# A change to a kernel

A Trainium2 kernel in raw Bass. Each change is traced through the code before it is run; then its result is given, and at the end why.

## The inputs

The reference program's inputs, by name, type and shape:

~~~text
x: float32 [32, 64, 128]
ctx_1024: float32 [32, 64, 128]
mask_1x1xSxS2_fk1: float32 [1, 1, 64, 64]
L0_attn_W_in: float32 [128, 2320]
L0_attn_conv_w: float32 [256, 4]
L0_attn_conv_b: float32 [256]
L0_attn_delta_param: float32 [16]
L0_attn_W_gate: float32 [128, 256]
L0_attn_norm_w: float32 [256]
L0_attn_W_out: float32 [256, 128]
L0_xattn_Wq: float32 [128, 128]
L0_xattn_bq: float32 [128]
L0_xattn_Wk: float32 [128, 128]
L0_xattn_bk: float32 [128]
L0_xattn_Wv: float32 [128, 128]
L0_xattn_bv: float32 [128]
L0_xattn_Wo: float32 [128, 128]
L0_xattn_bo: float32 [128]
L0_ffn_w_gate: float32 [16, 128]
L0_ffn_w1_e: float32 [16, 64, 128]
L0_ffn_w3_e: float32 [16, 64, 128]
L0_ffn_w2_e: float32 [16, 128, 64]
L0_ffn_w1_s: float32 [128, 128]
L0_ffn_w3_s: float32 [128, 128]
L0_ffn_w2_s: float32 [128, 128]
L1_attn_w_qkv: float32 [128, 384]
L1_attn_w_out: float32 [128, 128]
L1_attn_b_out: float32 [128]
L1_xattn_Wq: float32 [128, 128]
L1_xattn_Wkv: float32 [128, 256]
L1_xattn_Wout: float32 [128, 128]
L1_xattn_bout: float32 [128]
L1_ffn_proj_w: float32 [8, 128]
L1_ffn_proj_b: float32 [8]
L1_ffn_expert_bias: float32 [8]
L1_ffn_fc1_w: float32 [8, 256, 128]
L1_ffn_fc1_b: float32 [8, 256]
L1_ffn_fc2_w: float32 [8, 128, 256]
L1_ffn_fc2_b: float32 [8, 128]
L1_ffn_sh1_w: float32 [512, 128]
L1_ffn_sh1_b: float32 [512]
L1_ffn_sh2_w: float32 [128, 512]
L1_ffn_sh2_b: float32 [128]
~~~

## The kernel

This version passes the check below. Parts that the changes do not touch are left out, as marked.

~~~python
from contextlib import ExitStack
import concourse.bass as bass
from concourse import mybir
F32 = mybir.dt.float32
BF16 = mybir.dt.bfloat16
I32 = mybir.dt.int32
ALU = mybir.AluOpType
ACT = mybir.ActivationFunctionType
AX = mybir.AxisListType.X
P = 128
SEQ = 64
TOKENS = 2048
CHUNK = 512
NCH = TOKENS // CHUNK
TILES = CHUNK // P
# ... lines 16 to 20 left out
def build(nc, dram, out, where_c, where_w):
    with ExitStack() as ctx:
        _program(nc, ctx, dram, out, where_c, where_w)
def _program(nc, ctx, dram, out, where_c, where_w):
    def sb(name, shape, dt=F32):
        return ctx.enter_context(nc.sbuf_tensor("sb_" + name, shape, dt))
    def sem(name):
        return ctx.enter_context(nc.semaphore(name))
    bank = [ctx.enter_context(nc.psum_tensor(f"bank{k}", [P, 512], F32)) for k in range(8)]
# ... lines 30 to 36 stand in the diff
        return const_sb[:, a:a + n]
    def const_bf(name):
        return const(name).bitcast(BF16)
    def w(stage, name):
        a, n = where_w[stage][name]
        a -= 0 if stage else skip0
        return w_sb[stage][:, a:a + n]
    ident, centre, mean = const("ident"), const("centre"), const("mean")
    xs = sb("xs", [P, CHUNK])
# ... lines 46 to 49 left out
    s_x0 = sem("first_x_loaded")
# ... lines 51 to 62 left out
    s_xs = sem("x_copied")
    def wait(eng, s, value):
        if isinstance(value, int) and value <= 0:
            return
        eng.wait_ge(s, value + 1 if any(s is one_ahead for one_ahead in (s_x, s_lnv, s_cen, s_t1, s_zt)) else value)
    def settled(eng):
        eng.wait_ge(s_const, 16)
    def cols(c):
        return xT[:, bass.ts(c, CHUNK)] if isinstance(c, int) else xT[:, bass.ds(c * CHUNK, CHUNK)]
# ... lines 72 to 77 left out
    def norm_pe_var(pe, t):
        wait(pe, s_sq, t + 1)
        pe.matmul(bank[7][:], mean, sq[:], start=True, stop=True).then_inc(s_var, 1)
    def norm_act_square(act, t, centred=None):
        if centred is None:
            wait(act, s_resid, t + 1)
            act.activation(sq[:], resid[:], ACT.Square).then_inc(s_sq, 1)
        else:
            wait(act, s_cen, t + 1)
            act.activation(sq[:], centred, ACT.Square).then_inc(s_sq, 1)
    def norm_act_rstd(act, t, load=True):
# ... lines 89 to 91 left out
        act.activation(lnv[:], bank[7][:], ACT.Ln, bias=eps_ln[:]).then_inc(s_lnv, 1)
        wait(act, s_lnv, t + 1)
        wait(act, s_x, t)
        act.activation(rstd[:], lnv[:], ACT.Exp, scale=-0.5).then_inc(s_rstd, 1)
    def norm_dve_scale(dve, t, c, centred=None):
        wait(dve, s_rstd, t + 1)
        settled(dve)
        dve.tensor_tensor(cols(c), resid[:] if centred is None else centred, rstd[:], ALU.mult).then_inc(s_x, 1)
    def nothing(part):
# ... lines 101 to 104 left out
    def is_first(c):
        return isinstance(c, int) and c == 0
    def is_last(c):
        return isinstance(c, int) and c == NCH - 1
    def run(eng, fronts, pres, tails, opening):
# ... lines 110 to 117 stand in the diff
    after_prep = sb("centring", [P, 41])
    bcol, bcen, wmean = after_prep[:, 0:4], after_prep[:, 4:8], after_prep[:, 8:41]
# ... lines 120 to 122 left out
    to_centre = [(1, "wo", 0, 1), (2, "w2", 0, 9), (3, "wo", 0, 1), (4, "wo", 0, 1), (5, "s2", 0, 4), (5, "f2", 0, 8),
# ... lines 124 to 127 left out
    def fold_mean(n):
        at = sum(t[3] for t in to_centre[:n])
        return wmean[:, at:at + to_centre[n][3]]
    eps_ln = sb("eps_ln", [P, 1])
    eps_rms = sb("eps_rms", [P, 1])
# ... lines 133 to 136 left out
    def carve(start):
        at = [start]
        def take(n):
            at[0] += n
            assert at[0] <= 24624, at[0]
            return arena[:, at[0] - n:at[0]]
        return take
# ... lines 144 to 153 stand in the diff
    xcv = take(2 * SEQS * (SEQ + 3)).rearrange("p (m b t) -> p m b t", m=2, b=SEQS)
# ... lines 155 to 164 stand in the diff
    dtz = sb("dtz", [P, NH, NH])
    dta = sb("dta", [P, NH, NH])
# ... lines 167 to 178 stand in the diff
    s_zero = sem("zeros_set")
    s_v, s_vev = sem("v_ready"), sem("v_copied")
    s_xp, s_xcv = sem("x_projected"), sem("x_padded")
    s_cv, s_th, s_si = sem("taps_done"), sem("tanh_done"), sem("silu_done")
    s_gp, s_gt = sem("gate_projected"), sem("gate_tanh")
    s_tr, s_xbd = sem("x_transposed"), sem("x_by_batch")
    s_R, s_l, s_L = sem("decay_operand"), sem("decay_exponent"), sem("decay_exp")
    s_g, s_m, s_y = sem("g_ready"), sem("m_ready"), sem("y_ready")
    s_yg, s_ysq = sem("y_gated"), sem("y_squared")
    s_ss, s_po, s_rl, s_rms, s_t1 = (sem("y_square_sums"), sem("mixer_projected"), sem("rms_log"), sem("rms_ready"),
                                     sem("mixer_scaled"))
    def seqs(ap, b):
# ... lines 191 to 198 stand in the diff
    qg = take(4 * CHUNK).rearrange("p (g n) -> p g n", g=4)
# ... lines 200 to 206 left out
    qb, kb, bo1, mneg = sb("qb", [P, 4]), sb("kb", [P, 4]), sb("bo1", [P, 1]), sb("mneg", [P, SEQ])
# ... lines 208 to 216 left out
    take = carve(12000)
# ... lines 218 to 238 left out
    take = carve(0)
# ... lines 240 to 254 left out
                                                sem("window_inverse"), sem("window_weights"), sem("window_added"))
# ... lines 256 to 258 left out
    s_hs_read, s_wl, s_wb = sem("head_sums_read"), sem("window_log_sum"), sem("window_bounds")
    take = carve(6700)
# ... lines 261 to 263 left out
    take = carve(11840)
# ... lines 265 to 301 left out
    take = carve(0)
# ... lines 303 to 305 left out
    take = carve(6700)
# ... lines 307 to 352 left out
    SCALE_AT = {(2, 13): 0, (3, 5): 1, (3, 13): 2}
# ... lines 354 to 363 stand in the diff
        sync.dma_start(ctxT[:], dram["ctx"]).then_inc(s_ctx, 16)
        for n in range(1, STAGES):
            sync.dma_start(w_sb[n][:], dram[f"w{n}"]).then_inc(s_w[n], 16)
        for c in range(NCH):
            wait(sync, s_x, NCH * (STAGES - 1) + c + 1)
            done = NORM_ORDER[c]
            sync.dma_start(out[:, bass.ts(done, CHUNK)], xT[:, bass.ts(done, CHUNK)]).then_inc(s_out, 16)
        sync.wait_ge(s_out, 16 * NCH)
    @block.gpsimd
    def _(pool):
        def centre_weights():
            for n, (stage, name, first, many) in enumerate(to_centre):
                pool.wait_ge(s_wsum, n + 1)
                v, m = fold_tiles(stage, name, first, many), fold_mean(n)
                pool.tensor_scalar(m, m, -1.0 / 128, None, ALU.mult).then_inc(s_fold, 1)
# ... lines 379 to 385 stand in the diff
        def front0(c, hook, nxt):
            if not is_first(c):
                hook(0)
            for k in range(TILES):
                wait(pool, s_l, 8 * c + 2 * k - 2)
                a = la[:, 4 * c + k, :] if isinstance(c, int) else la[:, bass.ds(4 * c + k, 1), :].rearrange("p a h -> p (a h)")
                settled(pool)
                pool.tensor_tensor(decay[k % 2], a.unsqueeze(2).to_broadcast([P, NH, SEQ]),
                                   const("upto").unsqueeze(1).to_broadcast([P, NH, SEQ]), ALU.mult).then_inc(s_R, 1)
            if is_first(c):
                centre_weights()
        def tail0(c, part):
# ... lines 398 to 406 stand in the diff
                pool.wait_ge(s_y, TILES * NCH)
# ... lines 408 to 414 left out
        def pre3(c, piece):
            if piece == 4:
                wait(pool, s_wi, c + 1)
                pool.tensor_tensor(winv3, winv3, in_ab, ALU.mult).then_inc(s_wb, 1)
                wait(pool, s_wb, c + 1)
# ... lines 420 to 438 left out
        def stage4():
            pool.wait_ge(s_const, 16)
            for h in range(HALVES):
# ... lines 442 to 444 left out
                for j in range(4):
                    pool.tensor_tensor(qx4[:, half_rows(h), j, :], q,
                                       const("inner")[:, j:j + 1].unsqueeze(2).to_broadcast([P, 4, SEQ]), ALU.mult).then_inc(s_qx4, 1)
        setup_pool()
        run(pool, [front0, front1, front2, front3], [no_pre, no_pre, no_pre, pre3], [tail0, tail1, tail2, tail3], nothing)
        stage4()
    @block.scalar
    def _(act):
# ... lines 453 to 462 stand in the diff
            act.activation(la[:], bank[6][:, 0:256].rearrange("p (i h) -> p i h", i=NH), ACT.Abs).then_inc(s_dte, 1)
            act.wait_ge(s_dte, 2)
            act.activation(dtl[:], dta[:], ACT.Exp, scale=-1.0).then_inc(s_dte, 1)
# ... lines 466 to 493 stand in the diff
                wait(act, s_si, 2 * c)
                act.activation(th[:, m], xh[:, m], ACT.Tanh).then_inc(s_th, 1)
# ... lines 496 to 512 stand in the diff
                act.activation(Ls[u % 2].rearrange("p h t -> p (h t)"), bank[2 + u % 2][:], ACT.Exp).then_inc(s_L, 1)
# ... lines 514 to 526 stand in the diff
                norm_act_square(act, c, bank[6][:])
            if part == 2:
                norm_act_rstd(act, c, load=False)
        def pre1(c, piece):
            if piece == 0:
                wait(act, s_s, 8 * c)
                wait(act, s_kp, c + 1)
                for j in range(4):
                    act.activation(kx[:, :, j, :], bank[2][:].rearrange("p (b t) -> p b t", b=SEQS), ACT.Identity,
                                   scale=const("inner")[:, j:j + 1], bias=kb[:, j:j + 1]).then_inc(s_kx, 1)
            if piece == 1:
                wait(act, s_pv, 4 * c)
                for q, bk in enumerate((5, 0)):
                    wait(act, s_vp, 2 * c + q + 1)
                    for h2 in range(2):
                        for i in range(2):
                            r, o = slice(64 * h2, 64 * h2 + 64), 16 * i + 8 * h2
                            act.activation(vx[r, 4 * q:4 * q + 4, i, :, o:o + 8],
                                           bank[bk][r, :].rearrange("p (b g r) -> p b g r", b=4, g=4)[:, :, :, o:o + 8],
                                           ACT.Copy).then_inc(s_vx, 1)
        def front1(c, hook, nxt):
            if is_first(c):
                act.wait_ge(s_p1, 3)
                act.wait_ge(s_y, TILES * NCH)
# ... lines 551 to 554 left out
            def inverse(k):
                wait(act, s_pv, 4 * c + k + 1)
                wait(act, s_o, 4 * c + k - 1)
                act.activation(rden[k % 2], bank[1][:, P:2 * P], ACT.Ln).then_inc(s_dl, 1)
                wait(act, s_dl, 4 * c + k + 1)
                act.activation(rden[k % 2], rden[k % 2], ACT.Exp, scale=-1.0).then_inc(s_rd, 1)
            for i in range(8 + 2):
                if i >= 5 and i % 2 == 1:
                    inverse((i - 5) // 2)
                if i >= 2:
# ... lines 565 to 568 left out
                    act.activation(probT[k % 2][:, 2 * (u % 2):2 * (u % 2) + 2].rearrange("p g i n -> p (g i n)"),
                                   bank[0 if u % 2 else 5][:], ACT.Copy).then_inc(s_pt, 1)
# ... lines 571 to 587 left out
        def pre2(c, piece):
            if piece == 0:
                wait(act, s_lg, c + 1)
                wait(act, s_rc, R_OPS * c)
                act.activation(rt[:].rearrange("p k e -> p (k e)"), bank[4][:, 0:64], ACT.Tanh, scale=0.5).then_inc(s_rt, 1)
            if piece == 1:
                wait(act, s_ctp, c + 1)
                wait(act, s_cb, 8 * c)
                act.activation(combT[0:48, 0:CHUNK], bank[4][0:48, :].bitcast(BF16)[:, 0:CHUNK], ACT.Copy).then_inc(s_ct, 1)
# ... lines 597 to 626 left out
        def pre3(c, piece):
            if piece == 0:
                for n, dst in enumerate((lq, lk[:, :, 2:2 + SEQ])):
# ... lines 630 to 632 left out
                    act.activation(dst, src, ACT.Copy, scale=128.0 ** -0.5 if n == 0 else 1.0).then_inc(s_c3, 1)
# ... lines 634 to 648 left out
            if piece == 4:
                wait(act, s_ws, 2 * c + 2)
                wait(act, s_wn, c)
                act.activation(winv3, wden, ACT.Ln).then_inc(s_wl, 1)
                wait(act, s_wl, c + 1)
                act.activation(winv3, winv3, ACT.Exp, scale=-1.0).then_inc(s_wi, 1)
# ... lines 655 to 678 left out
        def k_copy4(h):
            wait(act, s_k4, h + 1)
            wait(act, s_t4, 4 * (2 * h - 4))
            act.activation(k4[h % 3], bank[4][:].rearrange("p (b t) -> p b t", b=4), ACT.Copy).then_inc(s_kx4, 1)
# ... lines 683 to 688 left out
        def v_by_head4(h):
            wait(act, s_v4, h + 1)
            wait(act, s_pv4, 2 * h - 2)
            for j in range(4):
                act.activation(vx4[:, half_rows(h), j, :, 8 * j:8 * j + 8],
                               bank[4][:].rearrange("p (b g r) -> p b g r", b=4, g=4)[:, :, :, 8 * j:8 * j + 8],
                               ACT.Copy).then_inc(s_vx4, 1)
# ... lines 696 to 701 left out
        def maxima_copy4(k):
            wait(act, s_tm4, k + 1)
            wait(act, s_t4, 4 * k - 4)
            act.activation(maxT4[k % 2], turned4, ACT.Copy).then_inc(s_mt4, 1)
# ... lines 706 to 737 left out
        def shared5(c, hook):
# ... lines 739 to 742 left out
            for n in range(4):
                wait(act, s_sf1, 4 * c + n + 1)
                wait(act, s_sf2, 4 * c + n - 3)
                act.activation(act5[n], bank[n][:], ACT.Gelu, bias=w(5, "sb1")[:, n:n + 1]).then_inc(s_sge, 1)
                if c == 0 and n == 0:
# ... lines 748 to 751 left out
                    act.activation(sg5, zt, ACT.Tanh, scale=0.5).then_inc(s_th5, 1)
        def gelu_ahead5(m):
            wait(act, s_f1, m + 1)
            wait(act, s_fd, m - 7)
            act.activation(gelu_ahead[m % 8], up_bank(0, m)[:], ACT.Gelu, bias=w(5, "b1")[:, m % 16:m % 16 + 1]).then_inc(s_ge, 1)
        def out_ahead5(q):
            wait(act, s_fd, 2 * q + 2)
            act.activation(out5[q], bank[6 + q % 2][:], ACT.Copy).then_inc(s_eo, 1)
        def gelu_up5(c, i):
            wait(act, s_f1, 16 * c + i + 1)
            wait(act, s_h5, 16 * (c - AHEAD) + i - 3)
            act.activation(act5[i % 4], up_bank(c, i)[:], ACT.Gelu, bias=w(5, "b1")[:, i:i + 1]).then_inc(s_ge, 1)
# ... lines 764 to 799 left out
    def _(dve):
        def setup_dve():
            dve.memset(eps_ln[:], LN_EPS).then_inc(s_eps, 1)
            dve.memset(eps_rms[:], RMS_EPS).then_inc(s_eps, 1)
# ... lines 804 to 806 left out
            dve.wait_ge(s_const, 16)
# ... lines 808 to 817 stand in the diff
            dt = bank[6][:, 0:256].rearrange("p (i h) -> p i h", i=NH)
            dve.tensor_tensor(dtz[:], dt, w(0, "delta").unsqueeze(1).to_broadcast([P, NH, NH]), ALU.add).then_inc(s_dtc, 1)
# ... lines 820 to 822 left out
            dve.wait_ge(s_dtc, 3)
# ... lines 824 to 832 stand in the diff
            for i in range(8):
                m, k = i % 2, (3, 0, 1, 2)[i // 2]
                x = xcv[:, m, :, k:k + SEQ]
# ... lines 836 to 844 left out
            for m in range(2):
                wait(dve, s_th, 2 * c + m + 1)
                wait(dve, s_tr, 2 * c)
                dve.scalar_tensor_tensor(out=xa[:, m].rearrange("p k n -> p (k n)"),
# ... lines 849 to 862 stand in the diff
                wait(dve, s_L, 8 * c + u + 1)
                wait(dve, s_y, 4 * c + k - 1)
# ... lines 865 to 872 stand in the diff
                    dve.tensor_reduce(fold_mean(u), fold_tiles(stage, name, first, many), AX, ALU.add).then_inc(s_wsum, 1)
            if is_first(c):
                dve.wait_ge(s_bv, 1)
                dve.wait_ge(s_w[5], 16)
# ... lines 877 to 882 stand in the diff
                dve.tensor_copy(bcen, bank[7][:, 4:8]).then_inc(s_bcp, 1)
        def tail0(c, part):
            if part == 0:
# ... lines 886 to 888 left out
                dve.tensor_tensor(resid[:], bank[7][:], rms_r, ALU.mult).then_inc(s_t1, 1)
                wait(dve, s_t1, c + 1)
                settled(dve)
                dve.tensor_tensor(resid[:], resid[:], cols(c), ALU.add).then_inc(s_resid, 1)
            if part == 1:
                norm_dve_scale(dve, c, c, bank[6][:])
        def pre1(c, piece):
            if piece == 0:
# ... lines 897 to 899 left out
                dve.tensor_copy(cdup, ctx_c.rearrange("p (b t) -> p b t", b=SEQS).unsqueeze(2)
                                .to_broadcast([P, SEQS, 2, SEQ])).then_inc(s_cd, 1)
# ... lines 902 to 907 left out
        def front1(c, hook, nxt):
            if is_first(c):
# ... lines 910 to 912 left out
                dve.tensor_tensor(qb[:], const("group"), w(1, "bq").to_broadcast([P, 4]), ALU.mult).then_inc(s_p1, 1)
                dve.tensor_tensor(kb[:], const("inner"), w(1, "bk").to_broadcast([P, 4]), ALU.mult).then_inc(s_p1, 1)
                dve.tensor_scalar(mneg[:], w(1, "mask"), -1000000000.0, None, ALU.mult).then_inc(s_p1, 1)
                dve.wait_ge(s_p1, 3)
                dve.wait_ge(s_y, TILES * NCH)
# ... lines 918 to 920 left out
            def masked(u):
                wait(dve, s_s, 8 * c + u + 1)
                wait(dve, s_tp, 8 * c + u - 2)
                dve.tensor_tensor(prob[u % 3].rearrange("p (h t) -> p h t", h=8),
                                  bank[2 + u % 3][:].rearrange("p (h t) -> p h t", h=8),
                                  mneg[:].unsqueeze(1).to_broadcast([P, 8, SEQ]), ALU.add).then_inc(s_ms, 1)
# ... lines 927 to 929 left out
            def less_max(u):
                wait(dve, s_mx, 8 * c + u + 1)
                s = prob[u % 3].rearrange("p (h t) -> p h t", h=8)
                dve.tensor_tensor(s, s, rowmax[u % 3][:].unsqueeze(2).to_broadcast([P, 8, SEQ]), ALU.subtract).then_inc(s_sb, 1)
# ... lines 934 to 1470 left out
        stage5(stage4(run(dve, [front0, front1, front2, front3], [no_pre, pre1, pre2, pre3], [tail0, tail1, tail2, tail3], opening4)))
# ... lines 1472 to 1484 stand in the diff
            pe.wait_ge(s_w[0], 16)
            for i in range(NH):
                mm = pe.matmul(bank[6][:, i * NH:(i + 1) * NH], xT[:, i * P:(i + 1) * P], w(0, "w_dt"),
# ... lines 1488 to 1510 stand in the diff
            if is_first(c):
# ... lines 1512 to 1526 stand in the diff
            def l_g(k):
                wait(pe, s_R, 4 * c + k + 1)
                for half in range(2):
                    u = 2 * k + half
                    if k == 0:
                        wait(pe, s_gt, 2 * c + 1 + half)
                    else:
                        wait(pe, s_L, 8 * c + u - 1)
                    pe.matmul(bank[2 + half][:].rearrange("p (h t) -> p h t", h=8), ident_bf,
                              const_bf("acausal").unsqueeze(1).to_broadcast([P, 8, SEQ]), start=True, stop=False)
# ... lines 1537 to 1564 stand in the diff
                if k:
                    y(k - 1)
            if is_first(c):
                pe.wait_ge(s_fold, 2)
                pe.wait_ge(s_dtc, 4)
                pe.matmul(bank[7][:, 0:1], w(1, "wo"), w(1, "bv"), start=True, stop=True).then_inc(s_bv, 1)
            y(TILES - 1)
            if is_first(c):
                pe.wait_ge(s_bcol, 4)
# ... lines 1574 to 1590 stand in the diff
            if part == 2:
                norm_pe_var(pe, c)
        def pre1(c, piece):
            if piece == 0:
                ctx_c = ctxT[:, bass.ts(c, CHUNK)] if isinstance(c, int) else ctxT[:, bass.ds(c * CHUNK, CHUNK)]
                wait(pe, s_ms, 8 * c - 2)
                wait(pe, s_x, c + 1)
                pe.matmul(bank[4][:], w(1, "wq"), cols(c), start=True, stop=True).then_inc(s_qp, 1)
# ... lines 1599 to 1608 left out
        def front1(c, hook, nxt):
            if is_first(c):
                pe.wait_ge(s_yg, 2 * NCH)
                pe.wait_ge(s_L, 8 * NCH)
                pe.wait_ge(s_m, 8 * NCH)
# ... lines 1614 to 1672 left out
        def tail1(c, part):
            t = NCH + c
            if part == 0:
                wait(pe, s_o, 4 * c + 4)
                wait(pe, s_lnv, t)
                pe.matmul(bank[7][:], w(1, "wo"), attn, start=True, stop=True).then_inc(s_po1, 1)
            if part == 2:
# ... lines 1680 to 1686 stand in the diff
                mm.then_inc(s_lg, 1)
            if piece == 1:
# ... lines 1689 to 1691 left out
                for k in range(TILES):
# ... lines 1693 to 1695 left out
        def front2(c, hook, nxt):
            if is_first(c):
                pe.wait_ge(s_pt, 8 * NCH)
                pe.wait_ge(s_o, TILES * NCH)
# ... lines 1700 to 1703 left out
            for n in range(9 + 2):
                if n < 9:
# ... lines 1706 to 1711 left out
                    pe.matmul(bank[n % 2][:], w1v[:, i, :], cols(c), start=True, stop=True).then_inc(s_g2, 1)
# ... lines 1713 to 1716 left out
                    pe.matmul(bank[2 + n % 2][:], w3v[:, i, :], cols(c), start=True, stop=True).then_inc(s_u2, 1)
# ... lines 1718 to 1752 left out
        def pre3(c, piece):
            if piece == 0:
                wait(pe, s_hs_read, 2 * c)
                wait(pe, s_x, 2 * NCH + c + 1)
                for n in range(3):
                    if n == 2:
                        wait(pe, s_c3, 3 * c)
                    pe.matmul(bank[2 + n][:], w(3, "wqkv")[:, n * P:(n + 1) * P], cols(c), start=True, stop=True).then_inc(s_q3, 1)
# ... lines 1761 to 1815 left out
        def rows(g):
            return slice(32 * g, 32 * g + 32)
# ... lines 1818 to 1833 left out
        def scores4(k, half):
            groups, key_groups = (2 * half, 2 * half + 1), KEY_GROUPS[2 * half:2 * half + 2]
            b0, e0 = 2 * (k % 4), 2 * ((k - 1) % 2)
            if k < PAIRS:
                wait(pe, s_kx4, 5 * (k // 2) + 5)
                wait(pe, s_qc4, k // 2 + 1)
                wait(pe, s_mx4, 4 * k + 2 * half)
            if k > 0:
                wait(pe, s_kx4, 5 * ((k - 1) // 2) + 1)
                wait(pe, s_qx4, 4 * ((k - 1) // 2) + 4)
                wait(pe, s_e4, 4 * (k - 1) - 2 + 2 * half)
# ... lines 1845 to 1961 left out
        def tail4(c, part):
            t = 4 * NCH + c
            if part == 0:
# ... lines 1965 to 1967 left out
                pe.matmul(bank[7][:], w(4, "wo"), attn4[c % 2], start=True, stop=True).then_inc(s_po4, 1)
            if part == 2:
# ... lines 1970 to 1976 stand in the diff
                mm.then_inc(s_lg5, 1)
# ... lines 1978 to 1980 left out
        def shared5(c, hook, it):
            for n in range(8):
                if n < 4:
                    wait(pe, s_sge, 4 * c + n - 3)
                    pe.matmul(bank[n][:], s1v[:, n, :], cols(c), start=True, stop=True).then_inc(s_sf1, 1)
# ... lines 1986 to 1994 left out
        def up_ahead5(m):
# ... lines 1996 to 1999 left out
            pe.matmul(up_bank(0, m)[:], f1v[:, m % 16, :], cols(m // 16), start=True, stop=True).then_inc(s_f1, 1)
# ... lines 2001 to 2046 left out
        def up5(c, i):
            wait(pe, s_ge, 16 * c + i - 3)
            pe.matmul(up_bank(c, i)[:], f1v[:, i, :], cols(c), start=True, stop=True).then_inc(s_f1, 1)
# ... lines 2050 to 2110 left out
def _layouts(np, a):
    B, S, D = a["x"].shape
    T = B * S
    f32 = np.float32
    def col(v):
        return np.ascontiguousarray(v).reshape(-1, 1)
    def rows(v):
        return np.broadcast_to(np.ascontiguousarray(v).reshape(1, -1), (128, v.size))
    def pad128(m):
        out = np.zeros((128, m.shape[1]), f32)
        out[:m.shape[0]] = m
        return out
    W_in = a["L0_attn_W_in"]
# ... lines 2124 to 2144 stand in the diff
              bq=col(a["L0_xattn_bq"]), bk=col(a["L0_xattn_bk"]), bv=col(a["L0_xattn_bv"]), bo=col(a["L0_xattn_bo"]),
              mask=np.concatenate([m, m], 0))
    def up(e, s):
        return np.concatenate([e.reshape(16 * 64, 128).T, s.T], 1)
    w2e = a["L0_ffn_w2_e"].transpose(0, 2, 1).reshape(8, 128, 128).transpose(1, 0, 2).reshape(128, -1)
    w3 = dict(wr=a["L0_ffn_w_gate"].T, w1=up(a["L0_ffn_w1_e"], a["L0_ffn_w1_s"]), w3=up(a["L0_ffn_w3_e"], a["L0_ffn_w3_s"]),
              w2=np.concatenate([w2e, a["L0_ffn_w2_s"].T], 1))
    w4 = dict(wqkv=a["L1_attn_w_qkv"], wo=a["L1_attn_w_out"], bo=col(a["L1_attn_b_out"]))
    w5 = dict(wq=a["L1_xattn_Wq"], wk=a["L1_xattn_Wkv"][:, :128], wv=a["L1_xattn_Wkv"][:, 128:], wo=a["L1_xattn_Wout"],
              bo=col(a["L1_xattn_bout"]))
    w6 = dict(wr=a["L1_ffn_proj_w"].T, br=rows(a["L1_ffn_proj_b"]), be=rows(a["L1_ffn_expert_bias"]),
# ... lines 2156 to 2159 left out
              s2=a["L1_ffn_sh2_w"].T.reshape(4, 128, 128).transpose(1, 0, 2).reshape(128, -1), sb2=col(a["L1_ffn_sh2_b"]))
    return {"x": a["x"].reshape(T, D).T, "ctx": a["ctx_1024"].reshape(T, D).T}, [w1, w2, w3, w4, w5, w6]
def _constants(np):
# ... lines 2163 to 2165 left out
    s, b = p % 64, p // 64
    out = {}
# ... lines 2168 to 2175 stand in the diff
    out["group"] = (c[:, None] // 32 == np.arange(4)[None, :]) / np.sqrt(8.0)
    out["inner"] = (c[:, None] // 8) % 4 == np.arange(4)[None, :]
    o64 = np.zeros((128, 2, 32))
# ... lines 2179 to 2182 left out
    o128 = np.zeros((128, 4, 32))
# ... lines 2184 to 2188 left out
    at = np.arange(64)[None, :]
# ... lines 2190 to 2194 left out
    for part in range(3):
# ... lines 2196 to 2199 left out
    for part in range(3):
# ... lines 2201 to 2220 left out
def _pack(np, parts):
    at, where = 0, {}
# ... lines 2223 to 2226 left out
def kernel(**inputs):
# ... lines 2228 to 2234 left out
    where_w = []
# ... lines 2236 to 2245 left out
~~~

## The check

Each version is built for the chip and then run in the instruction-level simulator with its race detector on. The run must end, and the outputs must be finite and agree with the reference within bounds. A version can fail by a data race, a semaphore race, a deadlock, NaN or inf, wrong values, a read of memory that it has not written, or a refusal by the build. The simulator fills memory that was never written with NaN and refuses most reads of bytes that still belong to an earlier tile.

## Change 1, to the kernel above

~~~diff
--- before.py
+++ after.py
@@ -30,7 +30,7 @@
     xT = sb("xT", [P, TOKENS])
     ctxT = sb("ctxT", [P, TOKENS])
     const_sb = sb("consts", [P, sum(n for _, n in where_c.values())])
-    skip0 = where_w[0]["wcT"][0] + where_w[0]["wcT"][1]
+    skip0 = where_w[0]["wC"][0] + where_w[0]["wC"][1]
     w_sb = [sb(f"w{n}", [P, sum(k for _, k in w.values()) - (0 if n else skip0)]) for n, w in enumerate(where_w)]
     def const(name):
         a, n = where_c[name]
@@ -110,8 +110,12 @@
         hook = nothing
         for front, pre, tail in zip(fronts, pres, tails):
             front(0, hook, lambda piece: pre(1, piece))
-            with eng.Fori(1, NCH - 1) as c:
-                front(c, lambda part: tail(c - 1, part), lambda piece: pre(c + 1, piece))
+            if front is fronts[0]:
+                for c in range(1, NCH - 1):
+                    front(c, lambda part: tail(c - 1, part), nothing)
+            else:
+                with eng.Fori(1, NCH - 1) as c:
+                    front(c, lambda part: tail(c - 1, part), lambda piece: pre(c + 1, piece))
             front(NCH - 1, lambda part: tail(NCH - 2, part), opening if front is fronts[-1] else nothing)
             hook = lambda part, tail=tail: tail(NCH - 1, part)
         return hook
@@ -144,10 +148,9 @@
     ident_bf = const_bf("ident_bf")
     NH, HD = 16, 16
     take = carve(0)
-    V = take(NH * CHUNK).rearrange("p (h n) -> p h n", h=NH)
-    wbT = V[:, 0:2, :].rearrange("p h n -> p (h n)")[:, 0:1024].rearrange("p (h n) -> p h n", n=P)
-    wcT = V[:, 2:4, :].rearrange("p h n -> p (h n)")[:, 0:1024].rearrange("p (h n) -> p h n", n=P)
-    KT = take(NH * P).rearrange("p (h n) -> p h n", h=NH)
+    BC = take(NH * CHUNK).rearrange("p (i n) -> p i n", i=NH)
+    bc_w = take(NH * P)
+    bc_w_tiles = bc_w.rearrange("p (i n) -> p i n", i=NH)
     decay = [take(NH * SEQ).rearrange("p (h t) -> p h t", h=NH) for _ in range(2)]
     Ls = [take(8 * SEQ).rearrange("p (h t) -> p h t", h=8) for _ in range(2)]
     Ms = [take(NH * SEQ).rearrange("p (h t) -> p h t", h=NH) for _ in range(2)]
@@ -155,10 +158,12 @@
     xh = take(2 * CHUNK).rearrange("p (m b t) -> p m b t", m=2, b=SEQS)
     th = take(2 * CHUNK).rearrange("p (m b t) -> p m b t", m=2, b=SEQS)
     xa = take(2 * CHUNK).rearrange("p (m k n) -> p m k n", m=2, k=TILES)
-    xbd = take(TILES * NH * 32).rearrange("p (k h b d) -> p k h b d", k=TILES, h=NH, b=2)
-    gt = take(TILES * 4 * SEQ).rearrange("p (k j t) -> p k j t", k=TILES, j=4)
-    yg = take(TILES * 4 * SEQ).rearrange("p (k j t) -> p k j t", k=TILES, j=4)
-    ysq = take(TILES * 4 * SEQ).rearrange("p (k j t) -> p k j t", k=TILES, j=4)
+    x_tok = take(TILES * NH * 32)
+    x_heads = x_tok.rearrange("p (k h e) -> p k h e", k=TILES, h=NH)
+    x_pairs = x_tok.rearrange("p (k g r e) -> p k g r e", k=TILES, g=NH // 2, r=2)
+    gt = take(2 * CHUNK).rearrange("p (b m k t) -> p b m k t", b=2, m=2, k=TILES)
+    yg = take(2 * CHUNK).rearrange("p (m k b t) -> p m k b t", m=2, k=TILES, b=2)
+    ysq = take(2 * CHUNK).rearrange("p (m k b t) -> p m k b t", m=2, k=TILES, b=2)
     rms_l = sb("rms_l", [P, CHUNK])[:]
     rms_r = sb("rms_r", [P, CHUNK])[:]
     la = sb("la", [P, NH, NH])
@@ -167,12 +172,9 @@
     dtl = sb("dtl", [P, NH, NH])
     cw = sb("cw", [P, 10])
     w0v = dict(w_x=w(0, "w_x").rearrange("p (m n) -> p m n", m=2),
-               w_gate=w(0, "w_gate").rearrange("p (b j n) -> p b j n", b=2, j=4),
-               w_out=w(0, "w_out").rearrange("p (b j n) -> p b j n", b=2, j=4))
-    rows_of = const("rows_of").rearrange("p (b n) -> p b n", b=2)
-    s_bc = sem("wb_wc_loaded")
-    s_kt = sem("head_products_ready")
-    s_ktc = sem("head_products_copied")
+               w_gate=w(0, "w_gate").rearrange("p (m n) -> p m n", m=2),
+               w_out=w(0, "w_out").rearrange("p (m n) -> p m n", m=2))
+    s_wb, s_wc = sem("wb_loaded"), sem("wc_loaded")
     s_dt = sem("dt_ready")
     s_dtc = sem("dt_chain")
     s_dte = sem("dt_softplus")
@@ -191,8 +193,7 @@
         return ap.rearrange("p (k b t) -> p k b t", k=TILES, b=2)[:, :, b, :]
     spare = sb("spare", [P, 8])
     s_zt = sem("logits_stored")
-    ysum2 = rms_r.rearrange("p (k j t) -> p k j t", k=TILES, j=2)
-    ysum1 = rms_l[:, 0:TILES * SEQ].rearrange("p (k t) -> p k t", k=TILES)
+    ysum = rms_r
     s_ys = sem("y_squares_added")
     take = carve(0)
     cdup = take(2 * CHUNK).rearrange("p (b i t) -> p b i t", b=SEQS, i=2)
@@ -354,10 +355,10 @@
     block = ctx.enter_context(nc.Block())
     @block.sync
     def _(sync):
-        for dst, name in ((wbT, "wbT"), (wcT, "wcT")):
+        sync.dma_start(xT[:, 0:CHUNK], dram["x"][:, 0:CHUNK]).then_inc(s_x0, 16)
+        for name, loaded in (("wB", s_wb), ("wC", s_wc)):
             a, n = where_w[0][name]
-            sync.dma_start(dst, dram["w0"][:, a:a + n].rearrange("p (h n) -> p h n", n=P)).then_inc(s_bc, 16)
-        sync.dma_start(xT[:, 0:CHUNK], dram["x"][:, 0:CHUNK]).then_inc(s_x0, 16)
+            sync.dma_start(bc_w[:, a:a + n], dram["w0"][:, a:a + n]).then_inc(loaded, 16)
         sync.dma_start(w_sb[0][:], dram["w0"][:, skip0:]).then_inc(s_w[0], 16)
         sync.dma_start(xT[:, CHUNK:], dram["x"][:, CHUNK:]).then_inc(s_x_in, 16)
         sync.dma_start(const_sb[:], dram["consts"]).then_inc(s_const, 16)
@@ -379,7 +380,7 @@
                 pool.wait_ge(s_fold, 2 * n + 1)
                 pool.tensor_tensor(v, v, m.unsqueeze(2).to_broadcast([P, many, P]), ALU.add).then_inc(s_fold, 1)
         def setup_pool():
-            pool.memset(xbd, 0.0).then_inc(s_zero, 1)
+            pool.memset(x_tok, 0.0).then_inc(s_zero, 1)
             pool.memset(xcv, 0.0).then_inc(s_zero, 1)
             pool.wait_ge(s_dtc, 4)
             pool.wait_ge(s_const, 16)
@@ -398,9 +399,7 @@
             if part == 0:
                 wait(pool, s_ysq, 2 * c + 2)
                 wait(pool, s_t1, c)
-                pool.tensor_tensor(ysum2, ysq[:, :, 0:2, :], ysq[:, :, 2:4, :], ALU.add).then_inc(s_ys, 1)
-                wait(pool, s_ys, 2 * c + 1)
-                pool.tensor_tensor(ysum1, ysum2[:, :, 0, :], ysum2[:, :, 1, :], ALU.add).then_inc(s_ys, 1)
+                pool.tensor_tensor(ysum.rearrange("p (k b t) -> p k b t", k=TILES, b=2), ysq[:, 0], ysq[:, 1], ALU.add).then_inc(s_ys, 1)
         def front1(c, hook, nxt):
             if is_first(c):
                 hook(0)
@@ -453,10 +452,6 @@
         def setup_act():
             load_set(act, EXP_LN_SET)
             act.wait_ge(s_eps, 2)
-            act.wait_ge(s_kt, NH)
-            for q in (0, 2, 1, 3):
-                h = q // 2 + 8 * (q % 2)
-                act.activation(KT[:, h:h + 7:2, :], bank[q][:].rearrange("p (h n) -> p h n", h=4), ACT.Copy).then_inc(s_ktc, 1)
         def dt_steps():
             act.wait_ge(s_dtc, 2)
             act.activation(dta[:], dtz[:], ACT.Abs).then_inc(s_dte, 1)
@@ -466,28 +461,26 @@
             act.wait_ge(s_dte, 3)
             act.activation(dtl[:], dtl[:], ACT.Ln, bias=one[:]).then_inc(s_dte, 1)
         def front0(c, hook, nxt):
-            def v_copy(h):
-                wait(act, s_v, 16 * c + h + 1)
-                act.activation(V[:, h, :], bank[h % 2][:], ACT.Copy).then_inc(s_vev, 1)
+            def bc_copy(n):
+                wait(act, s_v, 16 * c + n + 1)
+                act.activation(BC[:, n, :], bank[(4, 5, 0, 1)[n % 4]][:], ACT.Copy).then_inc(s_vev, 1)
             wait(act, s_g, 8 * c)
             if is_first(c):
-                act.wait_ge(s_kt, NH)
                 act.wait_ge(s_zero, 2)
-            for h in range(NH):
-                v_copy(h)
-                if is_first(c) and h == 6:
+            for n in range(NH):
+                bc_copy(n)
+                if is_first(c) and n == 6:
                     dt_steps()
-                if h == 4:
+                if n == 7:
                     hook(0)
-                if h == 7:
                     for m in range(2):
                         wait(act, s_xp, 2 * c + m + 1)
                         wait(act, s_cv, 8 * c)
                         act.activation(xcv[:, m, :, 3:], bank[2 + m][:].rearrange("p (b t) -> p b t", b=SEQS),
                                        ACT.Copy).then_inc(s_xcv, 1)
-                if h == 10:
+                if n == 11:
                     hook(1)
-                if h == 14:
+                if n == 15:
                     hook(2)
             for m in range(2):
                 wait(act, s_cv, 8 * c + 7 + m)
@@ -496,17 +489,16 @@
             for q in range(2):
                 wait(act, s_gp, 2 * c + q + 1)
                 wait(act, s_yg, 2 * c)
-                act.activation(gt[:, :, 2 * q:2 * q + 2, :].rearrange("p k j t -> p j k t"),
-                               bank[2 + q][:].rearrange("p (j k t) -> p j k t", j=2, k=TILES), ACT.Tanh,
+                act.activation(gt[:, :, q].rearrange("p b k t -> p k b t"),
+                               bank[2 + q][:].rearrange("p (k b t) -> p k b t", k=TILES, b=2), ACT.Tanh,
                                scale=0.5).then_inc(s_gt, 1)
             for m in range(2):
                 wait(act, s_tr, 2 * c + m + 1)
                 wait(act, s_y, 4 * c)
-                for b in range(2):
-                    r = slice(64 * b, 64 * b + 64)
-                    act.activation(xbd[r, :, 8 * m:8 * m + 8, b, :],
-                                   bank[4 + m][r, :].rearrange("p (k h d) -> p k h d", k=TILES, h=8), ACT.Copy,
-                                   scale=0.5).then_inc(s_xbd, 1)
+                for r in range(2):
+                    act.activation(x_pairs[:, :, 4 * m:4 * m + 4, r, 16 * r:16 * r + 16],
+                                   bank[4 + m][:].rearrange("p (k g r d) -> p k g r d", k=TILES, g=4, r=2)[:, :, :, r, :],
+                                   ACT.Copy, scale=0.5).then_inc(s_xbd, 1)
             for u in range(8):
                 wait(act, s_l, 8 * c + u + 1)
                 wait(act, s_m, 8 * c + u - 1)
@@ -514,13 +506,13 @@
             for q in range(2):
                 wait(act, s_yg, 2 * c + q + 1)
                 wait(act, s_ss, c)
-                act.activation(ysq[:, 2 * q:2 * q + 2], yg[:, 2 * q:2 * q + 2], ACT.Square).then_inc(s_ysq, 1)
+                act.activation(ysq[:, :, :, q, :], yg[:, :, :, q, :], ACT.Square).then_inc(s_ysq, 1)
         def tail0(c, part):
             if part == 0:
                 load_set(act, EXP_LN_SET)
                 wait(act, s_ss, c + 1)
                 wait(act, s_t1, c)
-                act.activation(rms_l, bank[6][:], ACT.Ln, scale=1.0 / 256, bias=eps_rms[:]).then_inc(s_rl, 1)
+                act.activation(rms_l, bank[6][:], ACT.Ln, scale=0.5, bias=eps_rms[:]).then_inc(s_rl, 1)
                 wait(act, s_rl, c + 1)
                 act.activation(rms_r, rms_l, ACT.Exp, scale=-0.5).then_inc(s_rms, 1)
             if part == 1:
@@ -808,10 +800,8 @@
             dve.wait_ge(s_w[0], 16)
             dve.tensor_scalar(cw[:, 0:8], w(0, "conv_w"), 0.5, None, ALU.mult)
             dve.tensor_scalar(cw[:, 8:10], w(0, "conv_b"), 0.5, None, ALU.mult)
-            for b in range(2):
-                for j in range(4):
-                    last = dve.tensor_scalar(w0v["w_out"][:, b, j, :], w0v["w_out"][:, b, j, :], w(0, "norm_w")[:, j:j + 1],
-                                             None, ALU.mult)
+            for m in range(2):
+                last = dve.tensor_scalar(w0v["w_out"][:, m, :], w0v["w_out"][:, m, :], w(0, "norm_w")[:, m:m + 1], None, ALU.mult)
             last.then_inc(s_prep, 1)
             dve.wait_ge(s_prep, 1)
             dve.wait_ge(s_dt, 1)
@@ -824,9 +814,7 @@
             dve.scalar_tensor_tensor(out=la[:], in0=la[:], scalar=-1.0, in1=dtz[:], op0=ALU.mult, op1=ALU.mult)\
                .then_inc(s_dtc, 1)
         def front0(c, hook, nxt):
-            wait(dve, s_g, 8 * c)
             settled(dve)
-            dve.tensor_copy(xs[:], cols(c)).then_inc(s_xs, 1)
             if is_first(c):
                 dve.wait_ge(s_zero, 2)
             hook(0)
@@ -849,14 +837,14 @@
                                          in0=th[:, m].rearrange("p b t -> p (b t)"), scalar=1.0,
                                          in1=xh[:, m].rearrange("p b t -> p (b t)"), op0=ALU.add, op1=ALU.mult)\
                    .then_inc(s_si, 1)
-            def gated(q):
-                wait(dve, s_y, 4 * c + 2 * q + 2)
+            def gated(b):
+                wait(dve, s_y, 4 * c + 4)
                 wait(dve, s_gt, 2 * c + 2)
                 wait(dve, s_po, c)
                 wait(dve, s_ysq, 2 * c)
-                dve.scalar_tensor_tensor(out=yg[:, 2 * q:2 * q + 2].rearrange("p k j t -> p (k j t)"),
-                                         in0=gt[:, 2 * q:2 * q + 2].rearrange("p k j t -> p (k j t)"), scalar=1.0,
-                                         in1=bank[q][:], op0=ALU.add, op1=ALU.mult).then_inc(s_yg, 1)
+                dve.scalar_tensor_tensor(out=yg[:, :, :, b, :], in0=gt[:, b], scalar=1.0,
+                                         in1=bank[b][:].rearrange("p (m k t) -> p m k t", m=2, k=TILES), op0=ALU.add,
+                                         op1=ALU.mult).then_inc(s_yg, 1)
             for u in range(8):
                 k, half = u // 2, u % 2
                 wait(dve, s_g, 8 * c + u + 1)
@@ -865,8 +853,6 @@
                 dve.tensor_tensor(Ms[k % 2][:, 8 * half:8 * half + 8, :],
                                   bank[4 + half][:].rearrange("p (h t) -> p h t", h=8), Ls[half], ALU.mult)\
                    .then_inc(s_m, 1)
-                if u == 6:
-                    gated(0)
                 if is_first(c):
                     stage, name, first, many = to_centre[u]
                     dve.wait_ge(s_w[stage], 16)
@@ -877,6 +863,7 @@
                 dve.tensor_tensor(bcol[:, 0:1], bank[7][:, 0:1], w(1, "bo"), ALU.add).then_inc(s_bcol, 1)
                 for n, b in enumerate((w(3, "bo"), w(4, "bo"), w(5, "sb2"))):
                     dve.tensor_copy(bcol[:, n + 1:n + 2], b).then_inc(s_bcol, 1)
+            gated(0)
             gated(1)
             if is_first(c):
                 dve.wait_ge(s_bcen, 1)
@@ -1472,13 +1459,6 @@
     @block.tensor
     def _(pe):
         def setup_pe():
-            pe.wait_ge(s_bc, 32)
-            for h in range(NH):
-                r = slice(64 * (h % 2), 64 * (h % 2) + 64)
-                i = h // 2
-                mm = pe.matmul(bank[2 * (h % 2) + i // 4][:, (i % 4) * P:(i % 4 + 1) * P], wcT[r, h // 2, :], wbT[r, h // 2, :],
-                               start=True, stop=True)
-                mm.then_inc(s_kt, 1)
             pe.wait_ge(s_x0, 16)
         def dt_products():
             pe.wait_ge(s_x_in, 16)
@@ -1488,23 +1468,25 @@
                                start=True, stop=True)
             mm.then_inc(s_dt, 1)
         def front0(c, hook, nxt):
-            for h in range(NH):
-                if is_first(c) and h in (0, 1, 2):
-                    pe.wait_ge(s_ktc, (1, 3, 4)[h])
-                if is_first(c) and h == 4:
+            for n in range(NH):
+                if is_first(c) and n % 8 == 0:
+                    pe.wait_ge((s_wb, s_wc)[n // 8], 16)
+                if is_first(c) and n == 4:
                     dt_products()
-                if h < 2:
-                    wait(pe, s_yg, 2 * c - 1 + h)
+                if n < 2:
+                    wait(pe, s_m, 8 * c)
+                elif n < 4:
+                    wait(pe, s_yg, 2 * c)
                 else:
-                    wait(pe, s_vev, 16 * c + h - 1)
-                pe.matmul(bank[h % 2][:], KT[:, h, :], cols(c), start=True, stop=True).then_inc(s_v, 1)
-                if h == 3:
+                    wait(pe, s_vev, 16 * c + n - 3)
+                pe.matmul(bank[(4, 5, 0, 1)[n % 4]][:], bc_w_tiles[:, n, :], cols(c), start=True, stop=True).then_inc(s_v, 1)
+                if n == 6:
                     hook(0)
-                if h == 9:
+                if n == 10:
                     hook(1)
-                if h == 13:
+                if n == 14:
                     hook(2)
-                if h == 5:
+                if n == 5:
                     wait(pe, s_L, 8 * c)
                     for m in range(2):
                         pe.matmul(bank[2 + m][:], w0v["w_x"][:, m, :], cols(c), start=True, stop=True).then_inc(s_xp, 1)
@@ -1512,15 +1494,11 @@
                 pe.wait_ge(s_const, 16)
                 pe.wait_ge(s_prep, 1)
             wait(pe, s_xcv, 2 * c + 2)
-            for j in range(4):
-                for b in range(2):
-                    mm = pe.matmul(bank[2 + j // 2][:, (j % 2) * 256:(j % 2) * 256 + 256], w0v["w_gate"][:, b, j, :],
-                                   seqs(cols(c), b), start=(b == 0), stop=(b == 1))
-                if j % 2:
-                    mm.then_inc(s_gp, 1)
+            for m in range(2):
+                pe.matmul(bank[2 + m][:], w0v["w_gate"][:, m, :], cols(c), start=True, stop=True).then_inc(s_gp, 1)
             for m in range(2):
                 wait(pe, s_si, 2 * c + m + 1)
-                wait(pe, s_m, 8 * c)
+                wait(pe, s_vev, 16 * c + 13 + m)
                 for k in range(TILES):
                     mm = pe.transpose(bank[4 + m][:, k * P:(k + 1) * P], xa[:, m, k, :], ident)
                 mm.then_inc(s_tr, 1)
@@ -1537,28 +1515,31 @@
                     pe.matmul(bank[2 + half][:], const("later"),
                               decay[k % 2][:, 8 * half:8 * half + 8, :].rearrange("p h t -> p (h t)"),
                               start=False, stop=True).then_inc(s_l, 1)
-                for half in range(2):
-                    u = 2 * k + half
-                    if k == 0:
-                        wait(pe, s_xbd, 4 * c + 4)
-                        wait(pe, s_vev, 16 * c + 16)
-                        wait(pe, s_xs, c + 1)
-                    else:
-                        wait(pe, s_m, 8 * c + u - 1)
-                    for b in range(2):
-                        q = (2 * k + b) * SEQ
-                        mm = pe.matmul(bank[4 + half][64 * b:64 * b + 64, :].rearrange("p (h t) -> p h t", h=8),
-                                       xs[:, q:q + SEQ], V[:, 8 * half:8 * half + 8, q:q + SEQ], start=True, stop=True)
-                    mm.then_inc(s_g, 1)
+                if k == 0:
+                    wait(pe, s_xbd, 4 * c + 4)
+                    wait(pe, s_vev, 16 * c + 16)
+                else:
+                    wait(pe, s_m, 8 * c + 2 * k)
+                for i in range(8):
+                    for half in range(2):
+                        r = slice(64 * half, 64 * half + 64)
+                        for b in range(2):
+                            q = (2 * k + b) * SEQ
+                            mm = pe.matmul(bank[4 + half][64 * b:64 * b + 64, i * SEQ:(i + 1) * SEQ], BC[r, i, q:q + SEQ],
+                                           BC[r, 8 + i, q:q + SEQ], start=True, stop=True)
+                mm.then_inc(s_g, 2)
             def y(k):
                 wait(pe, s_m, 8 * c + 2 * k + 2)
-                for j in range(4):
-                    for g in range(4):
-                        h = 4 * j + g
-                        q = (k % 2) * 256 + j * SEQ
-                        mm = pe.matmul(bank[k // 2][32 * g:32 * g + 32, q:q + SEQ],
-                                       xbd[:, k, h, :, :].rearrange("p b d -> p (b d)"), Ms[k % 2][:, h, :],
-                                       start=True, stop=True)
+                if k == 0:
+                    wait(pe, s_yg, 2 * c)
+                for m in range(2):
+                    for half in range(2):
+                        for g in range(4):
+                            for b in range(2):
+                                r = slice(64 * b, 64 * b + 64)
+                                at = (m * TILES + k) * SEQ
+                                mm = pe.matmul(bank[b][32 * g:32 * g + 32, at:at + SEQ], x_heads[r, k, 8 * m + 2 * g + half, :],
+                                               Ms[k % 2][r, 8 * half + 4 * m + g, :], start=(half == 0), stop=(half == 1))
                 mm.then_inc(s_y, 1)
             for k in range(TILES):
                 l_g(k)
@@ -1574,17 +1555,14 @@
                 pe.matmul(bank[7][:, 4:8], centre, bcol, start=True, stop=True).then_inc(s_bcen, 1)
         def tail0(c, part):
             if part == 0:
-                wait(pe, s_ys, 2 * c + 2)
+                wait(pe, s_ys, c + 1)
                 wait(pe, s_x, c)
-                for b in range(2):
-                    mm = pe.matmul(seqs(bank[6][:], b), rows_of[:, b, :], ysum1, start=True, stop=True)
-                mm.then_inc(s_ss, 1)
+                pe.matmul(bank[6][:], mean, ysum, start=True, stop=True).then_inc(s_ss, 1)
                 wait(pe, s_lnv, c)
                 wait(pe, s_bcp, 1)
-                for b in range(2):
-                    for j in range(4):
-                        mm = pe.matmul(seqs(bank[7][:], b), w0v["w_out"][:, b, j, :], yg[:, :, j, :],
-                                       start=(j == 0), stop=(j == 3))
+                for m in range(2):
+                    mm = pe.matmul(bank[7][:], w0v["w_out"][:, m, :], yg[:, m].rearrange("p k b t -> p (k b t)"),
+                                   start=(m == 0), stop=(m == 1))
                 mm.then_inc(s_po, 1)
             if part == 1:
                 norm_pe_centre(pe, c)
@@ -1680,7 +1658,7 @@
                 norm_pe_var(pe, t)
         def pre2(c, piece):
             if piece == 0:
-                wait(pe, s_xs, NCH + c + 1)
+                wait(pe, s_xs, c + 1)
                 wait(pe, s_ct, c)
                 for k in range(TILES):
                     mm = pe.matmul(bank[4][:, 16 * k:16 * k + 16], xs[:, k * P:(k + 1) * P], w(2, "wr"), start=True, stop=True)
@@ -1970,7 +1948,7 @@
                 norm_pe_var(pe, t)
             if part == 3:
                 pe.wait_ge(s_w[5], 16)
-                wait(pe, s_xs, 2 * NCH + c + 1)
+                wait(pe, s_xs, NCH + c + 1)
                 wait(pe, s_zt, c)
                 for k in range(TILES):
                     mm = pe.matmul(bank[7][:, HALF + 8 * k:HALF + 8 * k + 8], xs[:, k * P:(k + 1) * P], w(5, "wr"), start=True, stop=True)
@@ -2124,21 +2102,11 @@
     di, nh, ds, hd = 256, 16, 64, 16
     wB = W_in[:, di:di + nh * ds].reshape(D, nh, ds)
     wC = W_in[:, di + nh * ds:di + 2 * nh * ds].reshape(D, nh, ds)
-    wbT = wB.reshape(D, 8, 2, ds).transpose(2, 3, 1, 0).reshape(128, 8 * D)
-    wcT = wC.reshape(D, 8, 2, ds).transpose(2, 3, 1, 0).reshape(128, 8 * D)
-    wg = a["L0_attn_W_gate"].reshape(D, 4, 4, hd)
-    wgp = np.zeros((D, 2, 4, 4, 2, hd), f32)
-    wo = a["L0_attn_W_out"].reshape(4, 4, hd, D)
-    wop = np.zeros((4, 2, hd, 2, 4, D), f32)
-    nw = a["L0_attn_norm_w"].reshape(4, 4, hd)
-    nwp = np.zeros((4, 2, hd, 4), f32)
-    for b in range(2):
-        wgp[:, b, :, :, b, :] = wg
-        wop[:, b, :, b] = wo.transpose(1, 2, 0, 3)
-        nwp[:, b] = nw.transpose(1, 2, 0)
-    w1 = dict(wbT=wbT, wcT=wcT, w_x=W_in[:, :di], w_dt=W_in[:, di + 2 * nh * ds:],
-              delta=rows(a["L0_attn_delta_param"]), w_gate=wgp.reshape(D, -1), w_out=wop.reshape(128, -1),
-              norm_w=nwp.reshape(128, 4), conv_w=a["L0_attn_conv_w"].reshape(2, 128, 4).transpose(1, 0, 2).reshape(128, 8),
+    heads = [*range(0, nh, 2), *range(1, nh, 2)]
+    w1 = dict(wB=wB.reshape(D, -1), wC=wC.reshape(D, -1), w_x=W_in[:, :di], w_dt=W_in[:, di + 2 * nh * ds:][:, heads],
+              delta=rows(a["L0_attn_delta_param"][heads]), w_gate=a["L0_attn_W_gate"],
+              w_out=a["L0_attn_W_out"].reshape(2, 128, D).transpose(1, 0, 2).reshape(128, -1),
+              norm_w=a["L0_attn_norm_w"].reshape(2, 128).T, conv_w=a["L0_attn_conv_w"].reshape(2, 128, 4).transpose(1, 0, 2).reshape(128, 8),
               conv_b=a["L0_attn_conv_b"].reshape(2, 128).T)
     m = a["mask_1x1xSxS2_fk1"][0, 0]
     w2 = dict(wq=a["L0_xattn_Wq"].T, wk=a["L0_xattn_Wk"].T, wv=a["L0_xattn_Wv"].T, wo=a["L0_xattn_Wo"].T,
@@ -2168,8 +2136,6 @@
     out["ident"] = np.eye(128)
     out["centre"] = np.eye(128) - 1.0 / 128
     out["mean"] = np.full((128, 128), 1.0 / 128)
-    bp = (p // 16) % 2
-    out["rows_of"] = np.stack([np.broadcast_to((bp == k)[:, None], (128, 128)) for k in range(2)], 1)
     out["later"] = (b[:, None] == b[None, :]) & (s[:, None] > s[None, :])
     out["upto"] = s[:, None] <= np.arange(64)[None, :]
     out["acausal"] = np.where(np.arange(64)[None, :] < s[:, None], -30000.0, 0.0)
~~~

### Trace

1. The diff, in order.
- `skip0` ends at `wC` instead of `wcT`.
- `run`: stage 0's middle chunks are unrolled in Python, with `nothing` as `nxt`.
- Arena: `V`/`KT` become `BC`/`bc_w`. `xbd` becomes `x_tok`, `x_heads`, `x_pairs`, and `gt`, `yg`, `ysq` get new layouts.
- `w0v` loses the `b` dimension and `rows_of` goes. `s_bc`, `s_kt`, `s_ktc` go, and `s_wb, s_wc` come.
- `ysum` replaces `ysum1`/`ysum2`.
- Sync: x first, then two weight DMAs on `s_wb` and `s_wc`.
- Pool: memset of `x_tok`, one sum in `tail0`.
- ACT: the `KT` copy goes; `bc_copy` uses banks 4, 5, 0, 1; hooks move; new gt, x and ysq copies; Ln scale 0.5.
- DVE: `w_out` scaling, no `xs` copy, `gated(b)` after all four tiles.
- PE: B/C products, gate, g, y, sums, output product; `s_xs` counts drop by NCH.
- Host: weights, head order, constants.

2. Space. `BC` is 16*512 as `V` was, `bc_w` is 2048 as `KT` was, `x_tok` is 4*16*32 = 2048 as `xbd` was, and `gt`, `yg`, `ysq` are 1024 each as before. Arena offsets are unchanged. `w_gate` and `w_out` shrink from 1024 to 256 columns each, so the resident part falls.

3. Unrolling. For c = 1 and 2 the lambdas capture `c` but are called inside `front(c, ...)`, so late binding does no harm. `pres[0]` is `no_pre`, so `nothing` drops no work by its name. `cols`, `la` and `wait` each take integers. Closed by `isinstance(c, int)` in `cols` and in `front0` of Pool.

4. B/C products. n = 0, 1 go to banks 4, 5 after `wait(pe, s_m, 8 * c)`, whose DVE reads are the last on those banks. n = 2, 3 go to banks 0, 1 after `s_yg` 2c. n = 4 waits for `s_vev` 16c+1, the copy of n = 0 out of bank 4; n = 15 waits for 16c+12, the copy of n = 11 out of bank 1. ACT overwrites `BC` only after `wait(act, s_g, 8 * c)`. The transposes into banks 4 and 5 wait for `s_vev` 16c+13 and 16c+14, the copies of n = 12 and 13. These places are ordered.

5. Could the moved hooks deadlock? PE runs hook 0 after n = 6, hook 1 after 10, hook 2 after 14; ACT runs them after its copies 7, 11, 15. PE at n = 7 needs `s_vev` 16c+4, which ACT supplies before its hook. PE hook 1 needs the residual, which needs ACT hook 0, which needs PE product 7, already issued. PE hook 2 needs ACT's square after copy 11, and product 11 precedes it. ACT's rstd after copy 15 needs PE's variance issued before n = 15. No cycle in the printed lines.

6. The g products. Is the head order right? Tile i of `wB` holds heads 2i and 2i+1, in rows 0-63 and 64-127. Result column i of bank 4+half is head 2i+half, and `Ms` index 8*half+i matches `heads = [*range(0, nh, 2), *range(1, nh, 2)]` applied to `w_dt` and `delta`. Row tile `half` writes only bank 4+half, so the two row tiles never meet in one bank, a collision which the Trainium skill (PSUM page) warns of. The increment is `then_inc(s_g, 2)` four times, total 8 per chunk. DVE at u = 0 needs 8c+1 and sees 8c+2 only after the last matmul; the skill's TensorE page has matmuls completing in program order. At k = 1 PE waits for `s_m` 8c+2, both reads of k = 0. The skill's "compute semaphores by 1" leaves a small doubt about the 2.

7. The y products. `x_heads[r, k, 8*m + 2*g + half, :]` pairs with `Ms` index 8*half+4m+g, the same head. `x_pairs[..., r, 16 * r:16 * r + 16]` fills 16 columns and the memset leaves the other 16 zero. Does a second `start` erase a group? For fixed m, (g, b) starts at half 0 in bank b, quadrant g, and the next write to that bank and quadrant is half 1 on the same columns. Closed: one open group per bank and quadrant. Row tile b writes only bank b. The output partition 32g+16half+d is channel 128m+16*(2g+half)+d, natural order, which fits `w_gate`, `norm_w` and `w_out`.

8. Norm and gate. `mean` gives 1/128 of the sum over both m, and scale 0.5 gives 1/256, as before. `ysum` is `rms_r`; Pool writes it after `s_t1` c, ACT overwrites it after `s_ss`. `yg` is rewritten after `s_po` c, `ysq` after `s_ss` c. `s_ys` now counts one per chunk and PE waits for c+1. `gated(0)` and `gated(1)` both wait for `s_y` 4c+4, and PE's next products into banks 0, 1 wait for `s_yg`, so no PE write runs in banks 0, 1 then.

9. `s_xs`. Four increments vanish; the printed waits fall from NCH+c+1 to c+1 and from 2*NCH+c+1 to NCH+c+1, consistent.

10. New names. Where are `s_wb` and `s_wc` bound? The diff adds `s_wb, s_wc = sem("wb_loaded"), sem("wc_loaded")`. Is either name already taken? Further down, in the same function `_program`, an untouched line reads `s_hs_read, s_wl, s_wb = sem("head_sums_read"), sem("window_log_sum"), sem("window_bounds")`. That rebinds `s_wb`. The block bodies are defined after it, so every use of `s_wb` in them means `window_bounds`; `wb_loaded` is never used. Whether `s_wc` is rebound cannot be seen.

11. Consequence at the start. Sync's `.then_inc(loaded, 16)` for `wB` raises `window_bounds` to 16, and PE's `pe.wait_ge((s_wb, s_wc)[n // 8], 16)` waits on the same object. Stage 0 still works, since Pool's increments come in stage 3.

12. Consequence in stage 3. Pool runs `pool.tensor_tensor(winv3, winv3, in_ab, ALU.mult).then_inc(s_wb, 1)` and then `wait(pool, s_wb, c + 1)`. At c = 0 the wait is for 1, at c = 3 for 4. The semaphore already stands at 16 from the DMA, so all four waits pass before the multiply completes. The semaphore has no decrement in the printed code. The instruction after the wait is left out, but the wait exists to order a use of `winv3` behind its in-place update. The skill's GPSIMD page says that completion does not hold back the next Pool instruction. So the write of `winv3` and its next access have lost their only printed ordering. Any wait in stage 3 on `s_wb` for such a count by another engine would be empty in the same way.

13. Which form appears? Pool's increments come in stage 3, behind a chain of waits that follows PE's wait for 16 at the start, so the two uses are ordered. The failure left is an unordered write and read of `winv3`, though a detector might name the mixed semaphore first.

14. Weighing. The stage 0 rewrite holds up in layout, banks and counts. The certain fault on every schedule is the rebound `s_wb`, pre-filled to 16, which empties Pool's wait in `pre3`. The forecast is a data race on `winv3`, with a semaphore race as the second possibility and the increment of 2 a distant one.

Verdict before the run: it fails with a data race (chance of passing: 6 in 100).

### Result

The version failed with a data race.

~~~text
RaceCondition: Single-core race (core 0)
READ(sb_arena) without proper synchronization with prior op WRITE(sb_arena) which is Pool instruction #49, but this READ is only synchronized with Pool instructions through #46.
Prior Instruction I-191 :  PL TensorTensor wait:S[window_inverse]>=1 out=[dt.float32@sb_arena_set+6976:[[24624, 128], [1, 256]]] in=[dt.float32@sb_arena_set+6976:[[24624, 128], [1, 256]], dt.float32@sb_consts_set+2808:[[3320, 128], [1, 256]]] op=AluOpType.mult  update:S[window_bounds]++1
Current Instruction I-193 :  PL TensorTensor wait:S[window_bounds]>=1 out=[dt.float32@sb_arena_set+5440:[[24624, 128], [1, 1024]]] in=[dt.float32@sb_arena_set+5440:[[24624, 128], [1, 1024]], dt.float32@sb_arena_set+6976:[[24624, 128], [128, 2], [0, 4], [1, 128]]] op=AluOpType.mult  update:S[window_weights]++1
~~~

## Trying a fix

Steps 10 and 12 found it: I-191 writes `winv3` (arena +6976) as Pool #49, and I-193 reads it after `window_bounds` >= 1, already met by the DMA's 16, hence synchronized only through #46. The weight loads need unshared names; `s_wc` changes too, as a precaution.

~~~diff
--- before.py
+++ after.py
@@ -175,5 +175,5 @@
                w_gate=w(0, "w_gate").rearrange("p (m n) -> p m n", m=2),
                w_out=w(0, "w_out").rearrange("p (m n) -> p m n", m=2))
-    s_wb, s_wc = sem("wb_loaded"), sem("wc_loaded")
+    s_wb_loaded, s_wc_loaded = sem("wb_loaded"), sem("wc_loaded")
     s_dt = sem("dt_ready")
     s_dtc = sem("dt_chain")
@@ -357,5 +357,5 @@
     def _(sync):
         sync.dma_start(xT[:, 0:CHUNK], dram["x"][:, 0:CHUNK]).then_inc(s_x0, 16)
-        for name, loaded in (("wB", s_wb), ("wC", s_wc)):
+        for name, loaded in (("wB", s_wb_loaded), ("wC", s_wc_loaded)):
             a, n = where_w[0][name]
             sync.dma_start(bc_w[:, a:a + n], dram["w0"][:, a:a + n]).then_inc(loaded, 16)
@@ -1471,5 +1471,5 @@
             for n in range(NH):
                 if is_first(c) and n % 8 == 0:
-                    pe.wait_ge((s_wb, s_wc)[n // 8], 16)
+                    pe.wait_ge((s_wb_loaded, s_wc_loaded)[n // 8], 16)
                 if is_first(c) and n == 4:
                     dt_products()
~~~

With its own semaphore for each weight load, `window_bounds` starts at 0 and reaches c + 1 only when Pool's multiply of chunk c completes, so I-193 follows I-191. No semaphore is added, since both were already allocated, and both loads still supply 16. The remaining risk is a fault after the point where the run stopped, such as a count of `s_xs` in stage 4 or wrong values; the printed counts agree, so a pass is likely. Chance of passing: 90 in 100.

The patched version passed the check.

The pass confirms that stage 3's race is gone in the simulator; the patched version was not run on a chip. The patch cures the fault: Pool's wait once more depends on its own multiply, with the unrolling and the new stage 0 kept. Renaming `s_wc` was a precaution about left-out lines, and no run tested it alone. Any other user of `s_wb` would stand in left-out lines.

## Why change 1 failed

A wait orders a write only if increments that do not follow that write cannot satisfy it. The rule comes from the code and the race report. Before the change the `wbT` and `wcT` loads counted on `s_bc`, so no printed weight load raised `s_wb`.

Chip harm is unclear. The stale read that the GPSIMD page of the Trainium skill describes is one of partitions that a different core wrote. Both operands here cover 128 partitions, so each core reads what it wrote.

The trace in hindsight. The forecast was right. Steps 10 and 12 decided it and hold; step 12 rested on a left-out reader, which the message supplies. Step 5 leaned on partly left-out hook bodies; the patched version keeps them and passes. That pass also settles, in the simulator only, step 6's doubt about `then_inc(s_g, 2)`. Whether the failing version also rebinds `s_wc` stays open.

To carry over. When a change adds a semaphore name to a long function whose engine bodies are defined at the end, search the whole of that function for another binding of the same name, earlier or later, and recount every wait on it with the extra increments.
